# A change to a kernel

A Trainium2 kernel in raw Bass. Each change is traced through the code before it is run; then its result is given, and at the end why.

## The inputs

From the reference program:

~~~python
kernel_name = 'mk_conv_preact_d2_conv_nchw32_c6f2e0'
~~~

The reference program's inputs, by name, type and shape:

~~~text
x: float32 [16, 32, 256, 256]
L0_conv_conv_w: float32 [32, 96]
L0_conv_conv_b: float32 [32]
L0_conv_w1r: float32 [32, 32, 32, 32]
L0_conv_w1i: float32 [32, 32, 32, 32]
L0_conv_w2r: float32 [32, 32, 32, 32]
L0_conv_w2i: float32 [32, 32, 32, 32]
L1_conv_weight: float32 [32, 32, 3, 3]
L1_conv_bias: float32 [32]
~~~

## The kernel

This version passes the check below. Parts that the changes do not touch are left out, as marked.

~~~python
from contextlib import ExitStack
import numpy as np
import concourse.bass as bass
from concourse import mybir
F32 = mybir.dt.float32
F16 = mybir.dt.float16
ALU = mybir.AluOpType
ACT = mybir.ActivationFunctionType
AX_X = mybir.AxisListType.X
B, C, H, W = 16, 32, 256, 256
# ... lines 11 to 17 stand in the diff
KS = 4
# ... lines 19 to 24 stand in the diff
MJ = 4
MM = M2 // MJ
J = 4
GC = 4
NC = H // (J * GC)
RING = 4
GR = RING * GC
WP = W + 4
X0 = 2
NP = 3
NQD = NC // RING
IP = 4
PER = NC + IP + NC
SH = 128.0
SF = 4096.0
SY = 8.0
SW = 16384.0
def tables():
    def split(a):
        hi = a.astype(np.float16)
        return hi, (a - hi.astype(np.float64)).astype(np.float16)
    n = np.arange(256)
    ang = 2 * np.pi / 256
    fwd_h = np.concatenate([np.cos(ang * np.outer(n, np.arange(NK))), np.sin(ang * np.outer(n, np.arange(NK)))], 1)
    fwd_h = fwd_h.reshape(2, P, 2 * NK).transpose(1, 0, 2)
    th = np.stack(split(SF * fwd_h), 1)
    phi = ang * np.outer(n, np.arange(M2))
    c, s = np.cos(phi), np.sin(phi)
    of_cos = np.stack([np.stack([c, -s], 1)] * 2, 1)
    of_sin = np.stack([np.stack([-s, -c], 1), np.stack([s, c], 1)], 1)
    fwd_w = np.stack([of_cos, of_sin]).reshape(2, 2, P, 4 * M2).transpose(2, 0, 1, 3)
    tw = np.stack(split(SF * fwd_w), 1)
    kx = np.concatenate([np.arange(M1), -1 - np.arange(M1)])
    the = ang * np.outer(kx, n)
    inv_h = np.stack([np.concatenate([np.cos(the), -np.sin(the)]),
                      np.concatenate([np.sin(the), np.cos(the)])], 1) / (H * W)
    amp = np.where(np.arange(M2) == 0, 1.0, 2.0)[:, None]
    inv_w = np.concatenate([amp * np.cos(phi.T), -amp * np.sin(phi.T)])
    iw = np.concatenate([inv_w, inv_w])
    ch = np.arange(P) % C
    mean_of_group = (ch[:, None] // 2 == ch[None, :] // 2) / (2.0 * J)
    mats = np.stack([mean_of_group, np.full((P, P), 1.0 / P), np.eye(P)], 1)
    return {"t_fwd_h": np.ascontiguousarray(th), "t_fwd_w": np.ascontiguousarray(tw),
            "t_inv_h": inv_h.astype(np.float32), "t_inv_w": iw.astype(np.float32),
            "t_mats": mats.astype(np.float32)}
def wait(eng, sem, count):
    if not (isinstance(count, int) and count <= 0):
        eng.wait_ge(sem, count)
def program(nc, x, cw, cb, w1r, w1i, w2r, w2i, w3, b3, t_fwd_h, t_fwd_w, t_inv_h, t_inv_w, t_mats, out):
    stat_d = nc.dram_tensor("stat_scratch", [B, 2, C], F32).ap()
    modes_d = nc.dram_tensor("modes_scratch", [MJ, 2, B, 2, M1, MM * C], F32).ap()
    with ExitStack() as ctx:
        gmax = ctx.enter_context(nc.sbuf_tensor("gmax", [P, 1], F32))
        mats = ctx.enter_context(nc.sbuf_tensor("mats", [P, 3, P], F32))
        with ExitStack() as both:
            modes = both.enter_context(nc.sbuf_tensor("modes", [P, B, KS, M1 // KS, M2], F32))
            spectra(nc, x, t_fwd_h, t_fwd_w, t_mats, mats, modes, stat_d)
            mixing(nc, w1r, w1i, w2r, w2i, modes, modes_d, gmax)
        images(nc, x, cw, cb, w3, b3, t_inv_h, t_inv_w, mats, gmax, stat_d, modes_d, out)
def spectra(nc, x, t_fwd_h, t_fwd_w, t_mats, mats, modes, stat_d):
    N = B * NQ
    with ExitStack() as ctx:
        def sb(name, shape, dt):
            return ctx.enter_context(nc.sbuf_tensor(f"sp_{name}", shape, dt))
# ... lines 89 to 99 stand in the diff
        pad = sb("pad", [P, 1], F32)
        dm = sb("dm", [P, NG], F32)
        sq = sb("sq", [P, NG], F32)
        vv = sb("vv", [P, NG], F32)
        sd = sb("sd", [P, NG], F32)
        hv = sb("hv", [P, NG], F32)
        rs = sb("rs", [P, NG], F32)
        eps = sb("eps", [P, 1], F32)
        sn = sb("sn", [P, 2, NQ, NG], F32)
        sa = sb("sa", [1, B, 2, C], F32)
        ps_y = [ctx.enter_context(nc.psum_tensor(f"ps_y{i}", [P, 512], F32)) for i in range(4)]
        ps_x = ctx.enter_context(nc.psum_tensor("ps_x", [P, 3, 512], F32))
        ps_s = ctx.enter_context(nc.psum_tensor("ps_s", [P, 2, 256], F32))
# ... lines 113 to 125 stand in the diff
        y_hi = sem("y_hi")
        y_lo = sem("y_lo")
        x_ps = sem("x_ps")
        x_sb = sem("x_sb")
        moved = sem("moved")
        kept = sem("kept")
        stat_st = sem("stat_st")
        block = ctx.enter_context(nc.Block())
        @block.sync
        def _(sp):
            sp.dma_start(th[:], t_fwd_h).then_inc(tables_in, 16)
            sp.dma_start(tw[:], t_fwd_w).then_inc(tables_in, 16)
            sp.dma_start(mats[:], t_mats).then_inc(tables_in, 16)
            def load(b, q):
                sp.dma_start(xt[q][:].rearrange("p c a w -> p (c a) w"),
                             x[b, CC * q:CC * (q + 1)].rearrange("c (a p) w -> p (c a) w", a=2)).then_inc(x_in[q], 16)
            def store_statistics():
                sp.wait_ge(kept, 2 * B)
                sp.dma_start(stat_d.rearrange("(u b) t c -> u (b t c)", u=1), sa[:].rearrange("p b t c -> p (b t c)")
                             ).then_inc(stat_st, 16)
            def place(b, kk):
                if kk == 0:
                    sp.wait_ge(x_sb, b + 1)
                for s, q0, k0 in ((0, 0, kk), (1, int(kk == 0), (kk - 1) % KS)):
                    for ri in range(2):
                        sp.dma_start(modes[64 * s + 32 * ri:64 * s + 32 * ri + 32, b, k0],
                                     xi[32 * kk:32 * kk + 32, s, ri, q0:q0 + M1 // KS, :]).then_inc(moved, 16)
            for q in range(NQ):
                load(0, q)
# ... lines 155 to 206 stand in the diff
                for i in range(3):
                    w = min(4, KQ - 4 * i)
                    for part in range(4):
                        last = nc.scalar.mul(xi[:, part // 2, part % 2, 4 * i:4 * i + w],
# ... lines 211 to 399 stand in the diff
            return ctx.enter_context(nc.sbuf_tensor(f"mx_{name}", shape, dt))
        def sem(name):
            return ctx.enter_context(nc.semaphore(f"mx_{name}"))
        w = [sb(f"w{i}", [P, C, TQ, M2], F32) for i in range(2)]
        xx = [sb(f"xx{i}", [P, M2, 2, B], F32) for i in range(2)]
        g = [sb(f"g{i}", [P, 2, TQ, MM * C], F32) for i in range(2)]
        top = sb("top", [P, 1], F32)
        ps = [[ctx.enter_context(nc.psum_tensor(f"ps_m{i}{t}", [P, 512], F32)) for t in range(2)] for i in range(4)]
        w_in = [sem(f"w_in{i}") for i in range(2)]
        xx_a = sem("xx_a")
        xx_d = sem("xx_d")
        mixed = sem("mixed")
        g_out = sem("g_out")
        max_own = sem("max_own")
        g_st = [sem(f"g_st{i}") for i in range(2)]
        STORES = 16 * 2
        block = ctx.enter_context(nc.Block())
        def fill(copy, negate, dst, k, t, s):
            r, i = slice(64 * s, 64 * s + 32), slice(64 * s + 32, 64 * s + 64)
            def src(part):
                return modes[part, :, t, k, :].rearrange("p b k -> p k b")
            copy(dst[r, :, 0, :], src(r))
            copy(dst[r, :, 1, :], src(i))
            copy(dst[i, :, 1, :], src(r))
            return negate(dst[i, :, 0, :], src(i))
        @block.sync
        def _(sp):
            def load(k, slot):
                for part, src, t0 in ((0, w1r, TQ * k), (1, w1i, TQ * k),
                                      (2, w2r, M1 - TQ - TQ * k), (3, w2i, M1 - TQ - TQ * k)):
                    sp.dma_start(w[slot][32 * part:32 * part + 32], src[:, :, bass.ds(t0, TQ), :]).then_inc(w_in[slot], 16)
# ... lines 431 to 435 left out
            load(0, 0)
            load(1, 1)
            with sp.Fori(0, NT // 2 - 1) as h:
                for slot in range(2):
                    sp.wait_ge(mixed, TQ * (2 * h + slot + 1))
                    load(2 * h + slot + 2, slot)
# ... lines 442 to 446 left out
        def each_step(eng, body):
            for slot in range(2):
                body(0, slot)
            with eng.Fori(1, NT // 2) as h:
# ... lines 451 to 453 left out
        def _(act):
            def evacuate(h, slot, t):
                k = 2 * h + slot
                act.wait_ge(mixed, TQ * k + t + 1)
                if t == 0:
                    wait(act, max_own, 2 * (k - 1))
                    wait(act, g_st[slot], STORES * h)
                for s in range(2):
                    last = nc.scalar.copy(g[slot][:, s, t, :], ps[t][s][:, 0:MM * C])
                last.then_inc(g_out, 1)
            def body(h, slot):
                for t in range(TQ):
                    n = TQ * (2 * h + slot) + t
                    wait(act, mixed, n - 1)
                    fill(nc.scalar.copy, lambda o, a: nc.scalar.mul(o, a, -1.0), xx[t % 2], 2 * h + slot, t, 1).then_inc(xx_a, 1)
# ... lines 469 to 472 left out
                    elif not isinstance(h, int):
# ... lines 474 to 477 left out
        def _(dve):
# ... lines 479 to 485 left out
            def body(h, slot):
                k = 2 * h + slot
                for t in range(TQ):
                    n = TQ * k + t
                    wait(dve, mixed, n - 1)
                    fill(nc.vector.tensor_copy,
                         lambda o, a: nc.vector.tensor_scalar(o, a, -1.0, None, ALU.mult), xx[t % 2], k, t, 0
                         ).then_inc(xx_d, 1)
                if not (isinstance(k, int) and k == 0):
# ... lines 495 to 500 left out
        def _(pe):
            def body(h, slot):
                pe.wait_ge(w_in[slot], 64 * h + 64)
                for t in range(TQ):
# ... lines 505 to 507 left out
                    wait(pe, g_out, n - TQ + 1)
                    nc.tensor.matmul(ps[t][0][0:32, 511:512], xx[t % 2][:, 0].rearrange("p r b -> p (r b)"),
                                     xx[t % 2][:, 0, 0, 0:1], start=True, stop=True)
                    for m in range(MM):
                        for s in range(2):
                            rows = slice(64 * s, 64 * s + 64)
                            for j in range(MJ):
                                ky = MM * j + m
                                last = nc.tensor.matmul(
                                    ps[t][s][32 * j:32 * j + 32, C * m:C * (m + 1)],
# ... lines 518 to 521 left out
def images(nc, x, cw, cb, w3, b3, t_inv_h, t_inv_w, mats, gmax, stat_d, modes_d, out):
    with ExitStack() as ctx:
        def sb(name, shape, dt):
            return ctx.enter_context(nc.sbuf_tensor(f"im_{name}", shape, dt))
        def sem(name):
            return ctx.enter_context(nc.semaphore(f"im_{name}"))
        win = [sb(f"win{a}", [P, 2, GR, WP], F16) for a in range(2)]
        mid = [sb(f"mid{a}", [P, 2, GR, WP], F16) for a in range(2)]
        x1 = sb("x1", [P, H // J, W], F32)
        hn = [sb(f"hn{i}", [P, GC, W + 1], F32) for i in range(2)]
        gi = sb("gi", [P, H, C], F16)
        gm = sb("gm", [P, M2, C], F32)
        ih = sb("ih", [P, 2, H], F32)
        iw = sb("iw", [P, 2, W], F16)
        lw0 = sb("lw0", [P, 2, 2, 2, C], F16)
        lw1 = sb("lw1", [P, 2, 2, 3, C], F16)
        bs = sb("bs", [P, 2 * NC, 6], F32)
        sc0 = sb("sc0", [P, B, 2], F32)
        scc = sb("scc", [P, 2], F32)
        sc1 = sb("sc1", [P, 2], F32)
        mv = sb("mv", [P, 2], F32)
        mc = sb("mc", [P, 1], F32)
        pad = sb("pad", [P, 1], F32)
        dm = sb("dm", [P, 1], F32)
        vv = sb("vv", [P, 1], F32)
        sd = sb("sd", [P, 1], F32)
        hv = sb("hv", [P, 1], F32)
        rs = sb("rs", [P, 1], F32)
        ns = sb("ns", [P, 1], F32)
        eps = sb("eps", [P, 1], F32)
        b3p = sb("b3p", [P, 1], F32)
        dc = sb("dc", [1, C], F32)
        q = sb("q", [P, 4], F32)
        ps = ctx.enter_context(nc.psum_tensor("ps", [P, 2 * NP, 512], F32))
        ps_s = ctx.enter_context(nc.psum_tensor("ps_s3", [P, 512], F32))
        x_in = [sem(f"x1_in{i}") for i in range(2)]
        gm_in = sem("gm_in")
        def rows(t, b, kq, j):
            return t[b].rearrange("c (h k g j) w -> j c h k g w", j=J, g=2 * GC, k=2)[:, :, kq, j]
        def start_load(sp, b, kq, j):
            for r in range(J):
                sp.dma_start(x1[32 * r:32 * r + 32, bass.ds(4 * GC * kq + 2 * GC * j, 2 * GC), :],
                             rows(x, b, kq, j)[r]).then_inc(x_in[j], 16)
# ... lines 565 to 572 left out
        setup(nc, cw, cb, w3, b3, t_inv_h, t_inv_w, mats, gmax, stat_d, win, mid, ih, iw, lw0, lw1,
              sc0, eps, b3p, dc, q, ps_s, first_loads)
        h_out = sem("hn_out")
        hi_out = sem("win_hi")
        lo_out = sem("win_lo")
# ... lines 578 to 584 left out
        bn_out = sem("bn_out")
# ... lines 586 to 589 left out
        own = sem("own3")
# ... lines 591 to 593 left out
        std_out = sem("std3_out")
        norm_out = sem("norm3_out")
# ... lines 596 to 605 left out
        def mid_count(a, b, kq, slot):
            return 16 * len(copies(a, slot)) * (NC // RING * b + kq + 1)
        zeros = sb("zeros", [P, 2, 1, WP], F16)
        zeroed = sem("zeroed")
        stepped = sem("stepped")
        def peeled(eng, body):
            body(0)
            with eng.Fori(1, B - 1) as b:
                body(b)
            body(B - 1, last=True)
        @block.sync
        def _(sp):
            def step_over():
                sp.sem_inc(stepped, 1)
            def load(b, kq, j):
                wait(sp, x_in[j], 16 * J * (NQD * b + kq))
                step_over()
                wait(sp, o_st[j], 16 * J * (NQD * (b - 1) + kq + 1))
                start_load(sp, b, kq, j)
            def store(b, kq, j):
                sp.wait_ge(o_out, NC * b + RING * kq + 2 * j + 2)
                step_over()
                for r in range(J):
                    sp.dma_start(rows(out, b, kq, j)[r],
                                 x1[32 * r:32 * r + 32, bass.ds(4 * GC * kq + 2 * GC * j, 2 * GC), :]
                                 ).then_inc(o_st[j], 16)
            def shift(a, b, kq, slot):
                if not (isinstance(kq, int) and kq == 0 and slot < 3):
                    sp.wait_ge(conv[a], 2 * NC * b + 2 * (RING * kq + slot - RING + 1) + 1)
                    step_over()
                sp.wait_ge(lo_out, 2 * NC * b + NC * a + RING * kq + slot + 1)
                for dst, src in copies(a, slot):
                    sp.dma_start(dst, src).then_inc(mid_in[a][slot], 16)
            def body(b, last=False):
                shift(0, b, 0, 3)
                if not last:
                    wait(sp, inv_ps, IP * (b + 1))
                    load_modes(sp, b + 1)
                for j in range(2):
                    load(b, NQD - 1, j)
                with sp.Fori(1, NQD) as kq:
                    for slot in range(RING):
                        shift(0, b, kq, slot)
# ... lines 649 to 651 left out
                wait(sp, conv[1], 2 * NC * b)
# ... lines 653 to 659 left out
                with sp.Fori(2, NQD) as kq:
                    for slot in range(RING):
                        shift(1, b, kq, slot)
                        if slot % 2:
                            if not last:
                                load(b + 1, kq - 2, slot // 2)
                            store(b, kq - 1, slot // 2)
                sp.dma_start(mid[1][64:128, :, 0:1, :], zeros[64:128]).then_inc(below[1], 16)
                if not last:
                    shift(0, b + 1, 0, 0)
                    shift(0, b + 1, 0, 1)
                    load(b + 1, NQD - 2, 0)
                store(b, NQD - 1, 0)
                if not last:
                    shift(0, b + 1, 0, 2)
                    load(b + 1, NQD - 2, 1)
# ... lines 676 to 679 left out
            for kq in range(1, NQD - 1):
                for j in range(2):
                    load(0, kq, j)
            peeled(sp, body)
            for i in range(2):
                sp.wait_ge(o_st[i], 16 * J * B * NQD)
        @block.gpsimd
        def _(pool):
            nc.gpsimd.memset(zeros[:], 0.0).then_inc(zeroed, 1)
            def body(b, last=False):
                for n in range(2 * NC):
                    a, k = divmod(n, NC)
                    g0 = GC * k % GR
                    pool.wait_ge(hi_out, 2 * NC * b + n + 1)
                    nc.gpsimd.tensor_tensor(win[a][:, 1, g0:g0 + GC, X0:X0 + W + 1 - a], hn[n % 2][:, :, 0:W + 1 - a],
                                            win[a][:, 0, g0:g0 + GC, X0:X0 + W + 1 - a], ALU.subtract
                                            ).then_inc(lo_out, 1)
            peeled(pool, body)
        @block.scalar
        def _(act):
            def produce(a, b, k):
                n = 2 * NC * b + NC * a + k
                g0 = GC * k % GR
                wait(act, lo_out, n - 1)
                wait(act, conv[a], 2 * NC * b + max(0, 2 * (k - RING + 1)))
                wd = W + 1 - a
                if a == 0:
                    act.wait_ge(x_in[k // 2 % 2], 16 * J * (NQD * b + k // RING + 1))
                    s, t = scc[:, 0:1], scc[:, 1:2]
                    nc.scalar.activation(hn[k % 2][:, :, 0:W], x1[:, GC * k:GC * (k + 1)], ACT.Identity, bias=t, scale=s).then_inc(h_out, 1)
                    nc.scalar.activation(hn[k % 2][:, :, W:W + 1], x1[:, GC * k:GC * (k + 1), W - 1:W], ACT.Identity,
                                         bias=t, scale=s).then_inc(h_out, 1)
                    act.wait_ge(h_out, 3 * NC * b + 2 * k + 2)
                else:
                    nc.scalar.activation(hn[k % 2][:, :, 0:W], x1[:, GC * k:GC * (k + 1)], ACT.Identity,
                                         bias=sc1[:, 1:2], scale=sc1[:, 0:1]).then_inc(h_out, 1)
                    act.wait_ge(h_out, 3 * NC * b + 2 * NC + k + 1)
                nc.scalar.copy(win[a][:, 0, g0:g0 + GC, X0:X0 + wd], hn[k % 2][:, :, 0:wd]).then_inc(hi_out, 1)
            def invert(b, i, slot):
                act.wait_ge(inv_ps, IP * b + i + 1)
                for h in range(2):
                    last = nc.scalar.copy(
# ... lines 722 to 724 left out
            def body(b, last=False):
                nc.scalar.copy(scc[:], sc0[:, b:b + 1, :] if isinstance(b, int) else sc0[:, bass.ds(b, 1), :]).then_inc(scc_out, 1)
# ... lines 727 to 732 left out
                nc.scalar.activation(sd[:], ps_s[:, 1:2], ACT.Sqrt, bias=eps[:, 0:1], scale=SH ** -2).then_inc(std_out, 1)
                act.wait_ge(norm_out, b + 1)
# ... lines 735 to 741 left out
        LINKS = 9
        @block.vector
        def _(dve):
            def invert(b, i, slot):
                dve.wait_ge(inv_hi, IP * b + i + 1)
                for h in range(2):
                    last = nc.vector.tensor_tensor(
                        gi[64:128, :, 8 * i + h:8 * i + 8:2].rearrange("p h o -> p o h"),
                        ps[64 * h:64 * h + 64, 2 * slot:2 * slot + 2].rearrange("p a (c h) -> p (a c) h", c=2),
                        gi[0:64, :, 8 * i + h:8 * i + 8:2].rearrange("p h o -> p o h"), ALU.subtract)
                last.then_inc(inv_lo, 1)
            def constant_mode(b):
                dve.wait_ge(gm_in, 32 * b + 32)
                nc.vector.tensor_tensor(gm[0:1, 0, :], gm[0:1, 0, :], dc[:], ALU.add).then_inc(gm_dc, 1)
            def evacuate(a, b, k):
# ... lines 757 to 760 left out
                if a == 0:
                    nc.vector.scalar_tensor_tensor(
                        out=x1[:, GC * k:GC * (k + 1)].rearrange("p g w -> p (g w)"), in0=banks, scalar=q[:, 0:1],
                        in1=x1[:, GC * k:GC * (k + 1)].rearrange("p g w -> p (g w)"), op0=ALU.mult, op1=ALU.add).then_inc(x1_out, 1)
                    dve.wait_ge(x1_out, NC * b + k + 1)
                    for h in range(2):
                        last = nc.vector.bn_stats(bs[:, 2 * k + h, :],
                                                  x1[:, GC * k + 2 * h:GC * k + 2 * h + 2].rearrange("p g w -> p (g w)"))
                    last.then_inc(bn_out, 1)
                else:
                    nc.vector.scalar_tensor_tensor(
                        out=x1[:, GC * k:GC * (k + 1)].rearrange("p g w -> p (g w)"), in0=banks, scalar=q[:, 1:2],
                        in1=x1[:, GC * k:GC * (k + 1)].rearrange("p g w -> p (g w)"), op0=ALU.mult, op1=ALU.add
                        ).then_inc(o_out, 1)
            def statistics(b):
                m = LINKS * b
                dve.wait_ge(bn_out, NC * b + NC)
                nc.vector.tensor_copy(pad[:], bs[:, 0, 0:1])
                nc.vector.bn_aggr(mv[:], bs[:].rearrange("p n s -> p (n s)")).then_inc(own, 1)
                dve.wait_ge(own, m + 1)
                nc.vector.tensor_tensor(mc[:], mv[:, 0:1], b3p[:], ALU.subtract).then_inc(mean_in, 1)
                dve.wait_ge(mean_in, 2 * b + 1)
                dve.wait_ge(mean_out, 2 * b + 1)
                nc.vector.tensor_tensor(dm[:], mc[:], ps_s[:, 0:1], ALU.subtract).then_inc(own, 1)
                dve.wait_ge(own, m + 2)
                nc.vector.scalar_tensor_tensor(out=vv[:], in0=dm[:], scalar=dm[:, 0:1], in1=mv[:, 1:2],
                                               op0=ALU.mult, op1=ALU.add).then_inc(mean_in, 1)
                dve.wait_ge(std_out, b + 1)
                nc.vector.tensor_scalar(hv[:], ps_s[:, 1:2], 0.5 / SH ** 2, 0.5 * EPS / SH ** 2, ALU.mult, ALU.add
                                        ).then_inc(own, 1)
                nc.vector.reciprocal(rs[:], sd[:]).then_inc(own, 1)
                nc.vector.tensor_tensor(ns[:], b3p[:], ps_s[:, 0:1], ALU.add).then_inc(own, 1)
                dve.wait_ge(own, m + 5)
                nc.vector.tensor_scalar(dm[:], ns[:], -1.0, None, ALU.mult).then_inc(own, 1)
                nc.vector.tensor_tensor(hv[:], hv[:], rs[:], ALU.mult).then_inc(own, 1)
                dve.wait_ge(own, m + 7)
                nc.vector.scalar_tensor_tensor(out=rs[:], in0=sd[:], scalar=0.5, in1=hv[:], op0=ALU.mult, op1=ALU.add
                                               ).then_inc(own, 1)
                dve.wait_ge(own, m + 8)
                nc.vector.reciprocal(sc1[:, 0:1], rs[:]).then_inc(own, 1)
                dve.wait_ge(own, m + 9)
                nc.vector.tensor_tensor(sc1[:, 1:2], dm[:], sc1[:, 0:1], ALU.mult).then_inc(norm_out, 1)
            def body(b, last=False):
# ... lines 804 to 807 left out
                statistics(b)
# ... lines 809 to 919 left out
def setup(nc, cw, cb, w3, b3, t_inv_h, t_inv_w, mats, gmax, stat_d, win, mid, ih, iw, lw0, lw1,
          sc0, eps, b3p, dc, q, ps_s, first_loads):
    with ExitStack() as ctx:
        def sb(name, shape, dt):
            return ctx.enter_context(nc.sbuf_tensor(f"su_{name}", shape, dt))
        def sem(name):
            return ctx.enter_context(nc.semaphore(f"su_{name}"))
        c0 = sb("c0", [P, 3, C], F32)
# ... lines 928 to 941 left out
        own = sem("own_setup")
# ... lines 943 to 947 left out
        def _(sp):
            n = 0
            with nc.allow_non_contiguous_dma("weights are gathered once"):
                for j in range(J):
                    s = slice(32 * j, 32 * j + 32)
                    for t in range(3):
                        sp.dma_start(c0[s, t, :], cw[:, C * t:C * (t + 1)].rearrange("o c -> c o")).then_inc(loaded, 16)
# ... lines 955 to 971 left out
        def _(pe):
# ... lines 973 to 977 left out
            nc.tensor.matmul(ps_s[:, 384:387], ones[0:1, :], row[0:1, 0:3], start=True, stop=True).then_inc(max_ps, 1)
        @block.vector
        def _(dve):
            count = [0]
            def link(ins):
                count[0] += 1
                ins.then_inc(own, 1)
                dve.wait_ge(own, count[0])
# ... lines 986 to 1052 left out
~~~

## The check

Each version is built for the chip and then run in the instruction-level simulator with its race detector on. The run must end, and the outputs must be finite and agree with the reference within bounds. A version can fail by a data race, a semaphore race, a deadlock, NaN or inf, wrong values, a read of memory that it has not written, or a refusal by the build. The simulator fills memory that was never written with NaN and refuses most reads of bytes that still belong to an earlier tile.

## Change 1, to the kernel above

~~~diff
--- before.py
+++ after.py
@@ -11,7 +11,7 @@
 M1, M2 = 32, 32
 P = 128
 EPS = 1e-5
-CC = 8
+CC = 4
 NQ = C // CC
 NG = CC // 2
 NK = M1 + 1
@@ -19,6 +19,9 @@
 KP = -(-NK // KS) * KS
 KQ = KP // KS
 YK = NK + KP
+AHEAD = 4
+NHI = 4
+CA = 3
 ND = 4 * KS
 TQ = 4
 NT = M1 // TQ
@@ -89,11 +92,11 @@
         def sem(name):
             return ctx.enter_context(nc.semaphore(f"sp_{name}"))
         xt = [sb(f"xt{i}", [P, CC, 2, W], F32) for i in range(NQ)]
-        hi = [sb(f"hi{i}", [P, CC, 2, W], F16) for i in range(2)]
+        hi = [sb(f"hi{i}", [P, CC, 2, W], F16) for i in range(NHI)]
         lo = [sb(f"lo{i}", [P, CC, 2, W], F16) for i in range(2)]
         th = sb("th", [P, 2, 2, 2 * NK], F16)
         tw = sb("tw", [P, 2, 2, 2, 4 * M2], F16)
-        y = sb("y", [P, 2, 2, YK, C], F16)
+        y = [sb(f"y{i}", [P, 2, 2, YK, C], F16) for i in range(2)]
         xi = sb("xi", [P, 2, 2, KQ, M2], F32)
         st = sb("st", [P, CC, 6], F32)
         mv = sb("mv", [P, NG, 2], F32)
@@ -113,13 +116,14 @@
         tables_in = sem("tables_in")
         x_in = [sem(f"x_in{i}") for i in range(NQ)]
         ready = sem("ready")
+        bn_out = sem("bn_out")
         own = sem("own_chain")
         stats_in = sem("stats_in")
         stats_out = sem("stats_out")
         std_out = sem("std_out")
         norm_out = sem("norm_out")
         h_out = sem("h_out")
-        hi_out = sem("hi_out")
+        hi_d = sem("hi_d")
         hi_a = sem("hi_a")
         lo_out = sem("lo_out")
         y_ps = sem("y_ps")
@@ -155,52 +159,70 @@
             for q in range(NQ):
                 sp.wait_ge(lo_out, q + 1)
                 load(1, q)
-            with sp.Fori(1, B - 1) as b:
+            for q in range(NQ):
+                sp.wait_ge(lo_out, NQ + q + 1)
+                load(2, q)
+            with sp.Fori(2, B - 1) as b:
                 for q in range(NQ):
                     sp.wait_ge(lo_out, NQ * b + q + 1)
                     load(b + 1, q)
-                    for kk in ((), (0,), (1,), (2, 3))[q]:
-                        place(b - 1, kk)
-            for b in (B - 2, B - 1):
-                for q in range(NQ):
-                    place(b, q)
+                    if q < KS:
+                        place(b - 2, q)
+            for b in (B - 3, B - 2, B - 1):
+                for kk in range(KS):
+                    place(b, kk)
             store_statistics()
             sp.wait_ge(moved, 16 * ND * B)
             sp.wait_ge(stat_st, 16)
+        def images_in_pairs(eng, step):
+            def pair(h):
+                for par in range(2):
+                    for q in range(NQ):
+                        step(2 * h + par, q, par)
+            pair(0)
+            with eng.Fori(1, B // 2 - 1) as h:
+                pair(h)
+            pair(B // 2 - 1)
+        def later(b, q, k):
+            return b + (q + k) // NQ, (q + k) % NQ
+        def exists(b, q, k):
+            return not isinstance(b, int) or 0 <= NQ * b + q + k < N
         @block.gpsimd
         def _(pool):
-            def step(n, q):
-                pool.wait_ge(hi_out, 2 * n + 2)
+            def step(b, q, par):
+                n = NQ * b + q
+                pool.wait_ge(hi_d, n + 1)
                 pool.wait_ge(hi_a, n + 1)
-                wait(pool, y_ps, 4 * (n - 1))
-                nc.gpsimd.tensor_tensor(lo[q % 2][:], xt[q][:], hi[q % 2][:], ALU.subtract).then_inc(lo_out, 1)
-            for q in range(NQ):
-                step(q, q)
-            with pool.Fori(1, B) as b:
-                for q in range(NQ):
-                    step(NQ * b + q, q)
+                wait(pool, y_ps, 2 * (n - 1))
+                nc.gpsimd.tensor_tensor(lo[q % 2][:], xt[q][:], hi[q % NHI][:], ALU.subtract).then_inc(lo_out, 1)
+            images_in_pairs(pool, step)
         @block.scalar
         def _(act):
-            act.wait_ge(ready, 2)
-            def root(n):
+            act.wait_ge(ready, 3)
+            def root(b, q):
+                n = NQ * b + q
                 act.wait_ge(stats_out, 2 * n + 2)
-                nc.scalar.activation(sd[:], ps_s[:, 1, 0:NG], ACT.Sqrt, bias=eps[:, 0:1], scale=SH ** -2).then_inc(std_out, 1)
-            def normalise(n, q):
-                act.wait_ge(norm_out, n + 1)
+                nc.scalar.activation(sd[:], ps_s[:, 1, NG * (q % 2):NG * (q % 2 + 1)], ACT.Sqrt, bias=eps[:, 0:1],
+                                     scale=SH ** -2).then_inc(std_out, 1)
+            def normalise(b, q):
+                act.wait_ge(norm_out, NQ * b + q + 1)
                 for g in range(NG):
                     v = xt[q][:, 2 * g:2 * g + 2, :, :].rearrange("p c a w -> p (c a w)")
                     last = nc.scalar.activation(v, v, ACT.Identity, bias=sn[:, 1, q, g:g + 1], scale=sn[:, 0, q, g:g + 1])
                 last.then_inc(h_out, 1)
+            def high(b, q):
+                n = NQ * b + q
                 act.wait_ge(h_out, n + 1)
-                wait(act, y_ps, 4 * (n - 1))
-                nc.scalar.copy(hi[q % 2][:, CC // 2:CC], xt[q][:, CC // 2:CC]).then_inc(hi_a, 1)
-            def y_high(n, q):
-                for i in range(4):
-                    act.wait_ge(y_ps, 4 * n + i + 1)
-                    ch, wh = i // 2, i % 2
-                    c0 = CC * q + 4 * ch
-                    nc.scalar.mul(y[:, 0, wh, 0:2 * NK, c0:c0 + 4].rearrange("p k c -> p c k"),
-                                  ps_y[i][:, 0:8 * NK].rearrange("p (c k) -> p c k", c=4), SY / (SH * SF)).then_inc(y_hi, 1)
+                wait(act, y_ps, 2 * (n - NHI + 1))
+                nc.scalar.copy(hi[q % NHI][:, 0:CA], xt[q][:, 0:CA]).then_inc(hi_a, 1)
+            def y_high(b, q, par):
+                if q == 0:
+                    wait(act, x_ps, b - 1)
+                for wh in range(2):
+                    act.wait_ge(y_ps, 2 * (NQ * b + q) + wh + 1)
+                    nc.scalar.mul(y[par][:, 0, wh, 0:2 * NK, CC * q:CC * (q + 1)].rearrange("p k c -> p c k"),
+                                  ps_y[2 * (q % 2) + wh][:, 0:CC * 2 * NK].rearrange("p (c k) -> p c k", c=CC),
+                                  SY / (SH * SF)).then_inc(y_hi, 1)
             def modes_out(b):
                 act.wait_ge(x_ps, b + 1)
                 wait(act, moved, 16 * ND * b)
@@ -211,189 +233,178 @@
                                              ps_x[:, i, 0:w * P].rearrange("p (q r k) -> p r q k", q=w, r=4)[:, part],
                                              1.0 / (SY * SF))
                 last.then_inc(x_sb, 1)
-            def step(b, q, ahead=True):
-                n = NQ * b + q
-                first = isinstance(b, int) and b == 0
-                if ahead:
-                    root(n + 2)
-                if q == 1:
-                    wait(act, x_ps, b)
-                if not (first and q == 0):
-                    y_high(n - 1, (q - 1) % NQ)
-                if ahead:
-                    normalise(n + 2, (q + 2) % NQ)
-                if q == 1 and not first:
+            def step(b, q, par):
+                if exists(b, q, AHEAD):
+                    root(*later(b, q, AHEAD))
+                if exists(b, q, -1):
+                    y_high(*later(b, q, -1), par if q else 1 - par)
+                if exists(b, q, AHEAD - 2):
+                    normalise(*later(b, q, AHEAD - 2))
+                    high(*later(b, q, AHEAD - 2))
+                if q == NQ - 1 and exists(b, q, -NQ):
                     modes_out(b - 1)
-            for n in range(2):
-                root(n)
-                normalise(n, n)
-            for q in range(NQ):
-                step(0, q)
-            with act.Fori(1, B - 1) as b:
-                for q in range(NQ):
-                    step(b, q)
-            for q in range(NQ):
-                step(B - 1, q, ahead=q < 2)
-            y_high(NQ * B - 1, NQ - 1)
+            for n in range(AHEAD):
+                root(0, n)
+                if n >= 2:
+                    normalise(0, n - 2)
+                    high(0, n - 2)
+            images_in_pairs(act, step)
+            y_high(B - 1, NQ - 1, 1)
             modes_out(B - 1)
-        LINKS = 8
+        LINKS = 7
         @block.vector
         def _(dve):
             nc.vector.memset(eps[:], EPS / SH ** 2).then_inc(ready, 1)
-            nc.vector.memset(y[:, :, :, 2 * NK:YK, :].rearrange("p a b k d -> p (a b) (k d)"), 0.0).then_inc(ready, 1)
-            dve.wait_ge(ready, 2)
-            def statistics(b, q):
-                n = NQ * b + q
-                dve.wait_ge(x_in[q], 16 * b + 16)
-                for c in range(CC):
-                    last = nc.vector.bn_stats(st[:, c, :], xt[q][:, c].rearrange("p a w -> p (a w)"))
-                last.then_inc(own, 1)
-                dve.wait_ge(own, LINKS * n + 1)
+            for t in y:
+                nc.vector.memset(t[:, :, :, 2 * NK:YK, :].rearrange("p a b k d -> p (a b) (k d)"), 0.0).then_inc(ready, 1)
+            dve.wait_ge(ready, 3)
+            def rows_of(b, q, c):
+                if c == 0:
+                    dve.wait_ge(x_in[q], 16 * b + 16)
+                ins = nc.vector.bn_stats(st[:, c, :], xt[q][:, c].rearrange("p a w -> p (a w)"))
+                if c == CC - 1:
+                    ins.then_inc(bn_out, 1)
+            def rows_of_groups(b, q):
+                dve.wait_ge(bn_out, NQ * b + q + 1)
                 nc.vector.tensor_copy(pad[:], st[:, 0, 0:1])
                 for g in range(NG):
                     last = nc.vector.bn_aggr(mv[:, g, :], st[:, 2 * g:2 * g + 2, :].rearrange("p a b -> p (a b)"))
                 last.then_inc(stats_in, 1)
-            def scale(b, q, fillers):
+            def scale(b, q, between=()):
                 n = NQ * b + q
                 m = LINKS * n
-                fillers = iter(fillers)
-                def fill():
-                    for piece in next(fillers, ()):
+                between = iter(between)
+                mean, var = (ps_s[:, i, NG * (q % 2):NG * (q % 2 + 1)] for i in range(2))
+                def work():
+                    for piece in next(between, ()):
                         piece()
-                fill()
+                work()
                 dve.wait_ge(stats_in, 2 * n + 1)
                 dve.wait_ge(stats_out, 2 * n + 1)
-                nc.vector.tensor_tensor(dm[:], mv[:, :, 0], ps_s[:, 0, 0:NG], ALU.subtract).then_inc(own, 1)
-                fill()
+                nc.vector.tensor_tensor(dm[:], mv[:, :, 0], mean, ALU.subtract).then_inc(own, 1)
+                work()
+                dve.wait_ge(own, m + 1)
+                nc.vector.tensor_tensor(sq[:], dm[:], dm[:], ALU.mult).then_inc(own, 1)
+                work()
                 dve.wait_ge(own, m + 2)
-                nc.vector.tensor_tensor(sq[:], dm[:], dm[:], ALU.mult).then_inc(own, 1)
-                fill()
-                dve.wait_ge(own, m + 3)
                 nc.vector.tensor_tensor(vv[:], sq[:], mv[:, :, 1], ALU.add).then_inc(stats_in, 1)
-                fill()
+                work()
                 dve.wait_ge(std_out, n + 1)
-                nc.vector.tensor_scalar(hv[:], ps_s[:, 1, 0:NG], 0.5 / SH ** 2, 0.5 * EPS / SH ** 2, ALU.mult, ALU.add
-                                        ).then_inc(own, 1)
+                nc.vector.tensor_scalar(hv[:], var, 0.5 / SH ** 2, 0.5 * EPS / SH ** 2, ALU.mult, ALU.add).then_inc(own, 1)
                 nc.vector.reciprocal(rs[:], sd[:]).then_inc(own, 1)
-                fill()
+                work()
+                dve.wait_ge(own, m + 4)
+                nc.vector.tensor_tensor(hv[:], hv[:], rs[:], ALU.mult).then_inc(own, 1)
+                work()
                 dve.wait_ge(own, m + 5)
-                nc.vector.tensor_tensor(hv[:], hv[:], rs[:], ALU.mult).then_inc(own, 1)
-                fill()
-                dve.wait_ge(own, m + 6)
                 nc.vector.scalar_tensor_tensor(out=rs[:], in0=sd[:], scalar=0.5, in1=hv[:], op0=ALU.mult, op1=ALU.add
                                                ).then_inc(own, 1)
-                fill()
+                work()
+                dve.wait_ge(own, m + 6)
+                nc.vector.reciprocal(sn[:, 0, q, :], rs[:]).then_inc(own, 1)
                 dve.wait_ge(own, m + 7)
-                nc.vector.reciprocal(sn[:, 0, q, :], rs[:]).then_inc(own, 1)
-                dve.wait_ge(own, m + 8)
-                nc.vector.scalar_tensor_tensor(out=sn[:, 1, q, :], in0=ps_s[:, 0, 0:NG], scalar=-1.0,
-                                               in1=sn[:, 0, q, :], op0=ALU.mult, op1=ALU.mult).then_inc(norm_out, 1)
+                nc.vector.scalar_tensor_tensor(out=sn[:, 1, q, :], in0=mean, scalar=-1.0, in1=sn[:, 0, q, :],
+                                               op0=ALU.mult, op1=ALU.mult).then_inc(norm_out, 1)
                 if q == NQ - 1:
                     dve.wait_ge(norm_out, n + 1)
                     for r in range(2):
                         nc.vector.tensor_copy(sa[:, bass.ds(b, 1), :, r:C:2].rearrange("p u t n -> p (u t) n"),
                                               sn[0:1].rearrange("p t q g -> p t (q g)")).then_inc(kept, 1)
-            def high(n, q, part):
-                c = slice(CC // 4 * part, CC // 4 * (part + 1))
+            def high(b, q):
+                n = NQ * b + q
                 dve.wait_ge(h_out, n + 1)
-                if part == 0:
-                    wait(dve, y_ps, 4 * (n - 1))
-                nc.vector.tensor_copy(hi[q % 2][:, c], xt[q][:, c]).then_inc(hi_out, 1)
-            def y_low(n, q, i):
-                dve.wait_ge(y_hi, 4 * n + i + 1)
-                ch, wh = i // 2, i % 2
-                c0 = CC * q + 4 * ch
+                wait(dve, y_ps, 2 * (n - NHI + 1))
+                nc.vector.tensor_copy(hi[q % NHI][:, CA:CC], xt[q][:, CA:CC]).then_inc(hi_d, 1)
+            def y_low(b, q, par, wh):
+                dve.wait_ge(y_hi, 2 * (NQ * b + q) + wh + 1)
+                c = slice(CC * q, CC * (q + 1))
                 nc.vector.scalar_tensor_tensor(
-                    out=y[:, 1, wh, 0:2 * NK, c0:c0 + 4].rearrange("p k c -> p c k"),
-                    in0=ps_y[i][:, 0:8 * NK].rearrange("p (c k) -> p c k", c=4), scalar=SY / (SH * SF),
-                    in1=y[:, 0, wh, 0:2 * NK, c0:c0 + 4].rearrange("p k c -> p c k"),
+                    out=y[par][:, 1, wh, 0:2 * NK, c].rearrange("p k c -> p c k"),
+                    in0=ps_y[2 * (q % 2) + wh][:, 0:CC * 2 * NK].rearrange("p (c k) -> p c k", c=CC),
+                    scalar=SY / (SH * SF), in1=y[par][:, 0, wh, 0:2 * NK, c].rearrange("p k c -> p c k"),
                     op0=ALU.mult, op1=ALU.subtract).then_inc(y_lo, 1)
-            def step(b, q, next_one=True, next_but_one=True, before=True):
-                n = NQ * b + q
-                hs = [[lambda i=i: high(n + 1, (q + 1) % NQ, i)] if next_one else [] for i in range(2)]
-                ys = [[lambda i=i: y_low(n - 1, (q - 1) % NQ, i)] if before else [] for i in range(4)]
-                pieces = [hs[0], hs[1], [], ys[0], ys[1], ys[2], ys[3]]
-                if next_but_one:
-                    statistics(b + (q + 2) // NQ, (q + 2) % NQ)
-                    scale(b + (q + 2) // NQ, (q + 2) % NQ, pieces)
+            def step(b, q, par):
+                his = [lambda: high(*later(b, q, AHEAD - 3))] if exists(b, q, AHEAD - 3) else []
+                low = [[lambda wh=wh: y_low(*later(b, q, -2), par if q > 1 else 1 - par, wh)]
+                       if exists(b, q, -2) else [] for wh in range(2)]
+                bn = [[lambda c=c: rows_of(*later(b, q, AHEAD + 1), c)]
+                      if exists(b, q, AHEAD + 1) else [] for c in range(CC)]
+                aggr = [lambda: rows_of_groups(*later(b, q, AHEAD + 1))] if exists(b, q, AHEAD + 1) else []
+                pieces = [his, low[0], low[1], bn[0] + bn[1], bn[2], bn[3], aggr]
+                if exists(b, q, AHEAD):
+                    scale(*later(b, q, AHEAD), pieces)
                 else:
                     for piece in sum(pieces, []):
                         piece()
-            for q in range(2):
-                statistics(0, q)
-                scale(0, q, ())
-            for part in range(2):
-                high(0, 0, part)
-            for q in range(NQ):
-                step(0, q, before=q > 0)
-            with dve.Fori(1, B - 1) as b:
-                for q in range(NQ):
-                    step(b, q)
-            for q in range(NQ):
-                step(B - 1, q, next_but_one=q < 2, next_one=q < 3)
-            for i in range(4):
-                y_low(NQ * B - 1, NQ - 1, i)
+            def rows_first(q):
+                for c in range(CC):
+                    rows_of(0, q, c)
+                rows_of_groups(0, q)
+            for q in range(AHEAD):
+                rows_first(q)
+                scale(0, q)
+            rows_first(AHEAD)
+            for q in range(AHEAD - 3):
+                high(0, q)
+            images_in_pairs(dve, step)
+            for q in (NQ - 2, NQ - 1):
+                for wh in range(2):
+                    y_low(B - 1, q, 1, wh)
         @block.tensor
         def _(pe):
             pe.wait_ge(tables_in, 48)
-            pe.wait_ge(ready, 2)
-            def means(n):
-                pe.wait_ge(stats_in, 2 * n + 1)
-                nc.tensor.matmul(ps_s[:, 0, 0:NG], mats[:, 1, :], mv[:, :, 0], start=True, stop=True).then_inc(stats_out, 1)
-                pe.wait_ge(stats_in, 2 * n + 2)
-                nc.tensor.matmul(ps_s[:, 1, 0:NG], mats[:, 1, :], vv[:], start=True, stop=True).then_inc(stats_out, 1)
-            def along_h(n, q):
-                pe.wait_ge(lo_out, n + 1)
-                for i in range(4):
-                    wait(pe, y_lo, 4 * (n - 1) + i + 1)
-                    ch, wh = i // 2, i % 2
-                    for c in range(4):
-                        o = ps_y[i][:, 2 * NK * c:2 * NK * (c + 1)]
-                        k = 0
-                        for hh in range(2):
-                            for part, hl in ((hi, 0), (hi, 1), (lo, 0)):
-                                last = nc.tensor.matmul(
-                                    o, part[q % 2][:, 4 * ch + c, hh, wh * P:(wh + 1) * P], th[:, hl, hh, :],
-                                    start=(k == 0), stop=(k == 5))
-                                k += 1
-                    last.then_inc(y_ps, 1)
-            def along_w(b, part):
+            pe.wait_ge(ready, 3)
+            def mean(b, q, i):
+                pe.wait_ge(stats_in, 2 * (NQ * b + q) + i + 1)
+                nc.tensor.matmul(ps_s[:, i, NG * (q % 2):NG * (q % 2 + 1)], mats[:, 1, :], (mv[:, :, 0], vv[:])[i],
+                                 start=True, stop=True).then_inc(stats_out, 1)
+            def along_h(b, q, wh):
+                n = NQ * b + q
+                if wh == 0:
+                    pe.wait_ge(lo_out, n + 1)
+                wait(pe, y_lo, 2 * (n - 2) + wh + 1)
+                for c in range(CC):
+                    o = ps_y[2 * (q % 2) + wh][:, 2 * NK * c:2 * NK * (c + 1)]
+                    k = 0
+                    for hh in range(2):
+                        for part, hl in ((hi[q % NHI], 0), (hi[q % NHI], 1), (lo[q % 2], 0)):
+                            last = nc.tensor.matmul(o, part[:, c, hh, wh * P:(wh + 1) * P], th[:, hl, hh, :],
+                                                    start=(k == 0), stop=(k == 5))
+                            k += 1
+                last.then_inc(y_ps, 1)
+            def along_w(b, par, part):
                 if part == 0:
-                    pe.wait_ge(y_lo, 4 * NQ * b + 4 * NQ)
+                    pe.wait_ge(y_lo, 2 * NQ * b + 2 * NQ)
                     wait(pe, x_sb, b)
-                for kq in (range(KQ // 2), range(KQ // 2, KQ))[part]:
+                for kq in range(2 * part, min(KQ, 2 * (part + 1))):
                     k = 0
                     for cs in range(2):
                         for wh in range(2):
                             for yl, tl in ((0, 0), (0, 1), (1, 0)):
                                 last = nc.tensor.matmul(
                                     ps_x[:, kq // 4, (kq % 4) * P:(kq % 4 + 1) * P],
-                                    y[:, yl, wh, NK * cs + KS * kq:NK * cs + KS * (kq + 1), :].rearrange("p k c -> p (k c)"),
+                                    y[par][:, yl, wh, NK * cs + KS * kq:NK * cs + KS * (kq + 1), :].rearrange("p k c -> p (k c)"),
                                     tw[:, tl, cs, wh, :], start=(k == 0), stop=(k == 11))
                                 k += 1
-                if part == 1:
+                if part == WPARTS - 1:
                     last.then_inc(x_ps, 1)
-            def step(b, q, ahead=True):
-                n = NQ * b + q
-                last_image_left = q == 1 and not (isinstance(b, int) and b == 0)
-                if last_image_left:
-                    along_w(b - 1, 0)
-                if ahead:
-                    means(n + 2)
-                if last_image_left:
-                    along_w(b - 1, 1)
-                along_h(n, q)
-            means(0)
-            means(1)
-            for q in range(NQ):
-                step(0, q)
-            with pe.Fori(1, B - 1) as b:
-                for q in range(NQ):
-                    step(b, q)
-            for q in range(NQ):
-                step(B - 1, q, ahead=q < 2)
-            for part in range(2):
-                along_w(B - 1, part)
+            def step(b, q, par):
+                if exists(b, q, AHEAD):
+                    mean(*later(b, q, AHEAD), 1)
+                along_h(b, q, 0)
+                if exists(b, q, AHEAD + 1):
+                    mean(*later(b, q, AHEAD + 1), 0)
+                along_h(b, q, 1)
+                if 2 <= q < 2 + WPARTS and exists(b, q, -NQ):
+                    along_w(b - 1, 1 - par, q - 2)
+            WPARTS = -(-KQ // 2)
+            mean(0, 0, 0)
+            for q in range(AHEAD):
+                mean(0, q, 1)
+                mean(0, q + 1, 0)
+            images_in_pairs(pe, step)
+            for part in range(WPARTS):
+                along_w(B - 1, 1, part)
 def mixing(nc, w1r, w1i, w2r, w2i, modes, modes_d, gmax):
     with ExitStack() as ctx:
         def sb(name, shape, dt):
~~~

### Trace

1. Hunks in order.
- Constants: CC 8→4, so NQ=8, NG=2, N=B*NQ=128; KQ=9, YK=69. New AHEAD=4, NHI=4, CA=3.
- Buffers: eight `xt`, four `hi`, two `lo` at half size; `y` becomes two tiles.
- Semaphores: `bn_out` is new, `hi_d` replaces `hi_out`, LINKS 8→7, `ready` reaches 3.
- SP: image 2 is preloaded and `place` trails by two images.
- Pool, ACT, DVE, PE: all run through `images_in_pairs`. Counts become 2 per group for `y_ps`, `y_hi` and `y_lo`. `ps_s` gains parity columns `NG*(q%2)`, `ps_y` is indexed `2*(q%2)+wh`, and `along_w` has five parts.

2. Space. Per partition: modes 65536, xt 65536, hi 16384, lo 8192, th 528, tw 2048, y 2×17664=35328, xi 4608, sa 4096, mats 1536, and a few hundred bytes of small tiles. That is about 203.7 KB against about 208 KiB (212992), more than 5 KiB clear. PSUM: 4+3+1 = 8 banks. A group in `ps_y` uses 4*66=264 of 512 columns. `bn_stats` rows have 512 elements, as before.

3. Loop cover. Pairs are h=0, Fori 1..6, h=7, so images 0..15 each occur once with par=b%2. `exists` gates integers: at n=0 the offsets -1 and -2 are dropped; from n=123 the offset +5 is dropped and from n=124 the offset +4. Steps 2..127 make `y_low` for 0..125, and the tail adds 126 and 127. `root` covers 0..3 plus 4..127. PE `mean(.,0)` covers 0..4 in the prologue, then n+5; `mean(.,1)` covers 0..3, then n+4. These match the DVE calls.

4. Can the loop deadlock? At middle step n, DVE first does `high(n+1)`, needing h_out n+2 from ACT step n-1. Then `scale(n+4)` needs stats_out 2(n+4)+1 from PE step n-1. `y_low(n-2)` needs y_hi from ACT step n-1. vv raises stats_in, PE `mean(n+4,1)` follows, ACT `root(n+4)` raises std_out, and DVE goes on. PE `along_h(n,0)` needs y_lo 2(n-2)+1, which is issued before vv. `mean(n+5,0)` needs the aggr piece, which follows std_out. No cycle appears. ACT `modes_out(b-1)` at q=7 waits for x_ps b, set in PE step q=6 by part 4 (kq=8). Its moved wait 256(b-1) covers places through b-2, issued by SP in iteration b for q<4 or, for the last images, in the tail. That closes too.

5. Slot reuse. `hi` slot n%4: the writer of n waits for y_ps 2(n-3), so along_h(n-4) is complete, and it had waited on Pool's read. `lo`: the wait y_ps 2(n-1) covers n-2. `ps_y` parity: PE waits y_lo 2(n-2)+wh+1, which follows ACT through y_hi. `y[par]`: ACT waits x_ps b-1, so along_w(b-2) is done, and DVE's low write follows that ACT write through y_hi. The pad rows 66..68 of both y tiles are zeroed under `ready` 3; the last read is 33+32..33+36=69. `xt[q]` is reloaded after lo_out, and Pool had waited on both hi halves.

6. DVE chain. own increments: dm 1, sq 2, hv 3, rs 4, hv 5, rs 6, sn0 7. The waits are m+1, m+2, m+4, m+5, m+6, m+7, which fits LINKS=7. `st` is read after bn_out n+1. `mv` for n+5 is rewritten at the seventh `work()`, after vv(n+4) has read it and after PE's read was acknowledged by stats_out. `sd` is rewritten by root(n+5) only after vv(n+5), later than its DVE readers. `sn` slot q is rewritten eight groups later; DVE had meanwhile passed h_out for its reader.

7. `ps_s` is `[P, 2, 256]` F32, 2048 bytes: a single bank. Are all PE writes ordered with the other engines' reads? Mean-n+4 readers: dm precedes vv's increment, hence precedes `mean(n+4,1)`. ACT's root read precedes std_out, and DVE's hv read follows it. Those are ordered.

8. The last reader is `scalar_tensor_tensor(out=sn[:, 1, q, :], in0=mean, ...)`. The `pieces` list places `aggr` seventh, and the seventh `work()` runs before `reciprocal(sn[:, 0, q, :], rs[:])`. Thus `last.then_inc(stats_in, 1)` for n+5 fires before the sn1 read of `mean` for n+4 is even issued.

9. Numbers at n=0: DVE runs scale(4). Its aggr raises stats_in to 2*5+1=11. PE, after along_h(0,0), waits at `mean(0,5,0)` for 11 and may then write `ps_s[:, 0, 2:4]`, q=5 being odd. DVE is still to do the reciprocal, wait own 35, and read `ps_s[:, 0, 0:2]`. Addresses differ, so values survive in an address-only model. PE's intervening waits are stats_in 10, lo_out 1, y_lo (nothing yet) and stats_in 11; none names norm_out or own. DVE does not wait for stats_out 11 until its next scale. Nothing orders the write with the read in either direction.

10. Does disjoint addressing excuse it? In the Trainium skill's PSUM page, a TensorE write and a VectorE read in the same bank and 32-partition quadrant collide even at disjoint columns, and the guard must be by bank. Both accesses span all 128 partitions of the bank. Before the change, `statistics` for the next group was issued after the previous `scale` ended, and it waited on own for its `bn_stats`, behind the sn1 read on DVE's FIFO; that guard left with the interleaving. The prologue keeps it through `rows_first(q)` after `scale`, so the first exposure is at step 0, repeated on each step through n=122.

11. Remaining places: `ps_x` is guarded by x_sb and x_ps. `ps_y` banks for ACT's n-1 and DVE's n-2 differ by parity. The statistics copy into `sa` maps q*2+g with r to channel 4q+2g+r, correctly. No wrong value or unwritten read was found.

12. Weighing: space, counts, slots and progress all close. The one open place is the same-bank pair of PE `mean(n+5, 0)` and DVE's sn1 read of `ps_s`, separated by columns only. The forecast is a bank conflict reported as a data race at the first main step. The remaining doubt is whether the detector judges by bank or by bytes.

Verdict before the run: it fails with a data race (chance of passing: 35 in 100).

### Result

The version failed with a data race.

~~~text
PsumBankConflict: PSUM bank conflict (core 0): PE WRITE(ps_s) and the earlier DVE READ(ps_s) both use PSUM bank 7, partitions 0-31, and nothing orders them: the earlier instruction is DVE instruction #92 and engine PE is only synchronized with DVE instructions through #90.
Prior Instruction I-1639 : DVE TensorScalarPtr wait:S[sp_own_chain]>=35 out=[dt.float32@sp_sn_set+24:[[32, 128], [1, 2]]] in=[dt.float32@ps_s_set:[[512, 128], [1, 2]], -1, dt.float32@sp_sn_set+8:[[32, 128], [1, 2]]] op0=AluOpType.mult reverse0=False op1=AluOpType.mult reverse1=False apply_transpose=False is_tensor_scalar_addr=False is_scalar_tensor_tensor=True is_tensor_tensor_scan=False negate_second_output=False  update:S[sp_norm_out]++1
Current Instruction I-3661 :  PE Matmult wait:S[sp_stats_in]>=11 out=[dt.float32@ps_s_set+2:[[512, 128], [1, 2]]] in=[dt.float32@sp_mv_set:[[4, 128], [2, 2]], dt.float32@mats_set+128:[[384, 128], [1, 128]]] start_tensor_calc=True stop_tensor_calc=True tile_size=(128, 128) tile_position=(0, 0)  update:S[sp_stats_out]++1
~~~

## Trying a fix

Steps 8 to 10 found this fault. The message's PE write at stats_in 11 is `mean(0, 5, 0)`; DVE #92, after own 35, is the sn1 read for group 4. This repair orders that read, signalled by `norm_out` 5, before the write.

~~~diff
--- before.py
+++ after.py
@@ -356,4 +356,6 @@
             pe.wait_ge(ready, 3)
             def mean(b, q, i):
+                if i == 0:
+                    wait(pe, norm_out, NQ * b + q)
                 pe.wait_ge(stats_in, 2 * (NQ * b + q) + i + 1)
                 nc.tensor.matmul(ps_s[:, i, NG * (q % 2):NG * (q % 2 + 1)], mats[:, 1, :], (mv[:, :, 0], vv[:])[i],
~~~

Each `mean(.., 0)` for group m now waits for `norm_out` m, raised by the sn1 read of group m-1. Group 0 waits for nothing. After the aggregate of group m, DVE reaches that increment through waits on `own` alone, so no cycle can form. The increments come from one engine in order, and no space is added. What remains is a second fault that the first one hid, in `ps_x`, `y` or the tail. Chance of passing: 86 in 100.

The patched version passed the check.

The run confirms that ordering the mean matmul behind the sn1 read satisfies the check, and no second fault showed; the patched version was not run on a chip. The patch cures the fault, since `norm_out` is raised by the reading instruction itself. It gives up the overlap of `mean(.., 0)`, and of the `along_h(.., 1)` queued behind it, with the last two scale instructions. The parity columns stay.

## Why change 1 failed

Separate columns do not make two accesses to `ps_s` independent. The deciding rule, in both the message and the Trainium skill's PSUM page, goes by bank and 32-partition quadrant, so the write of the next mean and the last read of the current one must be ordered. The change releases that write from an aggregation that DVE issues before the read, and nothing orders the two.

Before the change, `statistics` for the next group followed the whole of `scale` on DVE, and its `own` wait stood before the aggregation that released the matmul.

A chip is exposed too: if the accesses overlap in time, the skill gives a collision error with wrong read data. Whether they would overlap was not measured.

The trace in hindsight. Steps 8 to 10 decided it, and the message bears out both counts and both column offsets.

Step 2 is slightly off: "about 203.7 KB". The listed items alone add to 203,792 bytes, before the small tiles; the margin stated still holds, as about 212,800 less 203,792 is about 9,000.

Step 12's doubt, "whether the detector judges by bank or by bytes", is settled: by bank and partitions. Step 7's ordered readers hold, since `dm`, the root and `hv` all precede the aggregation.

To carry over. When a change releases a TensorE write to PSUM earlier, as interleaving the next group's statistics into a chain on VectorE does, check that the write is still ordered, one way or the other, with every other engine's access to the same bank and 32-partition quadrant, or give it another bank. Separate columns in the same bank and quadrant give no protection.
